# A change to a kernel

A Trainium2 kernel in raw Bass. Each change is traced through the code before it is run; then its result is given, and at the end why.

## The inputs

The reference program's inputs, by name, type and shape:

~~~text
x: float32 [64, 128, 384]
adj: int32 [64, 128, 128]
L0_gnn_W1: float32 [384, 384]
L0_gnn_b1: float32 [384]
L0_gnn_W2: float32 [384, 384]
L0_gnn_b2: float32 [384]
L0_gnn_W3: float32 [384, 384]
L0_gnn_b3: float32 [384]
L0_gnn_W4: float32 [384, 384]
L0_gnn_b4: float32 [384]
L0_ffn_weight_t: int8 [384, 384]
L0_ffn_bias: float32 [384]
~~~

## The kernel

This version passes the check below. Parts that the changes do not touch are left out, as marked.

~~~python
from contextlib import ExitStack
import concourse.bass as bass
from concourse import mybir
ALU = mybir.AluOpType
ACT = mybir.ActivationFunctionType
AX = mybir.AxisListType
F32 = mybir.dt.float32
F16 = mybir.dt.float16
BF16 = mybir.dt.bfloat16
I32 = mybir.dt.int32
U32 = mybir.dt.uint32
EPS = 1e-5
SCALE = 28.0
NEG = -1e9
KEEP = 3e38
ACT_SCALE = 0.02
EFF_SCALE = ACT_SCALE * 0.01
MAGIC = 1.5 * 2.0**23
XS = 16.0
PS = 4096.0
DIA, NOSELF, PRIOR = range(3)
BY_Y, BY_A, BY_V = range(3)
TINY = 1e-20
class Step:
    def __init__(self, eng, value, peeled):
        self.value = value
        self.peeled = peeled
        self.plus = {k: max(0, value + k) if peeled else value + k for k in (-2, -1, 0, 1, 2)}
        if not peeled:
            for k in self.plus:
                eng.compute_val(self.plus[k])
    def __add__(self, k):
        return self.plus[k]
    def __sub__(self, k):
        return self.plus[-k]
def build(nc, x, adj, W1, b1, W2, b2, W3, b3, W4, b4, Wq, bias, out):
    B, P, D = x.shape
    G = 4
    NG = B // G
    C = D // P
    Y2 = D + 1
    assert P == 128 and D % P == 0 and B % (2 * G) == 0 and D < 512
    with ExitStack() as ctx:
        def sb(name, shape, dt=F32):
            return ctx.enter_context(nc.sbuf_tensor(name, shape, dt))
        def sem(name):
            return ctx.enter_context(nc.semaphore(name))
        def sems(name, n):
            return [sem(f"{name}{i}") for i in range(n)]
        ps = ctx.enter_context(nc.psum_tensor("ps", [P, 8, 512], F32))
        ring_w = [ps[:, 4 + i, :] for i in range(4)]
        u_bank = [ps[:, i, :].bitcast(BF16) for i in (0, 1)]
        q_bank = [ps[:, i, :] for i in (2, 1, 3)]
        pt_bank = [ps[:, i, :] for i in (3, 0)]
        ft_bank = [ps[:, i, :].bitcast(F16) for i in (0, 2)]
        gt_bank = [ps[:, i, :] for i in (2, 1)]
        xt_bank = [ps[:, i, :] for i in (0, 1, 2)]
        s_bank = ps[:, 3, :]
        w_in = sb("w_in", [P, 4, C, D + 1])
        wq_in = sb("wq_in", [P, C, D // 4], I32)
        wq = sb("wq", [P, C, D], BF16)
        b9 = sb("b9", [3 * C, P])
        bcol = sb("bcol", [P, 3, C])
        brow = sb("brow", [P, 3, D])
        bwide = sb("bwide", [P, 2, C, P])
        w4t = sb("w4t", [P, C, D])
        a32 = sb("a32", [P, C, D + 1])
        c32 = sb("c32", [P, D + 1])
        c_col = sb("c_col", [P, C])
        c_diag = sb("c_diag", [P, C, P])
        b3w4 = sb("b3w4", [P, D])
        y32 = sb("y32", [P, C, 2 * D])
        a_hi = sb("a_hi", [P, C, D], F16)
        a_lo = sb("a_lo", [P, C, D], F16)
# ... lines 75 to 85 left out
        r_k = sb("r_k", [P, 1])
        beta_s = sb("beta_s", [P, 1])
        c_s = sb("c_s", [P, C])
        k_att = sb("k_att", [P, 1])
        k_neg = sb("k_neg", [P, 1])
        neg_s = sb("neg_s", [P, 1])
        six_s = sb("six_s", [P, 1])
        k_out = sb("k_out", [P, 1])
        b34 = sb("b34", [P, D])
        mhalf = sb("mhalf", [P, G])
        x_t = sb("x_t", [P, 2, G, D])
        adj_t = sb("adj_t", [P, 2, G, P], I32)
        st1 = sb("st1", [P, G, 6])
        mv1 = sb("mv1", [P, G, 2])
        ve1 = sb("ve1", [P, G])
        rs1 = sb("rs1", [P, G])
        mr1 = sb("mr1", [P, G])
        nm1 = sb("nm1", [P, G])
        xn = sb("xn", [P, G, D])
        xb = sb("xb", [P, 2, G, D])
        xt_hi = sb("xt_hi", [P, 2, C, G * P], F16)
        xt_lo = sb("xt_lo", [P, 2, C, G * P], F16)
        q_hi = sb("q_hi", [P, C, G * P], F16)
        q_lo = sb("q_lo", [P, C, G * P], F16)
        y_hi = sb("y_hi", [P, 2, G, 2 * D + 2], F16)
        y_lo = sb("y_lo", [P, 2, G, 2 * D + 2], F16)
        keep0 = sb("keep0", [P, 2, G, P])
        keep1 = sb("keep1", [P, G, P])
        bound = sb("bound", [P, 2, G, P])
        masked = sb("masked", [P, 3, G, P])
        mx = sb("mx", [P, 2, G])
        mx_prior = sb("mx_prior", [P, G])
        rsum_hl = sb("rsum_hl", [P, G])
        r2 = sb("r2", [P, G])
        attmax = sb("attmax", [P, 2, G])
        ebias = sb("ebias", [P, 3, G])
        allm = sb("allm", [P, G])
        ex = sb("ex", [P, 3, G, P])
        esum = sb("esum", [P, 3, G])
        rsum = sb("rsum", [P, 3, G])
        rr = sb("rr", [P, G])
        u = sb("u", [P, G, P])
        fexp = sb("fexp", [P, G, P])
        f2 = sb("f2", [P, G, P])
        fsum = sb("fsum", [P, G])
        rf = sb("rf", [P, G])
        fn = sb("fn", [P, G, P])
        pn = sb("pn", [P, G, P])
        f_hl = sb("f_hl", [P, 2, G, P], F16)
        ft_hl = sb("ft_hl", [P, 2, G, P], F16)
# ... lines 136 to 138 left out
        gt_lo = sb("gt_lo", [P, G * P], F16)
        x1 = sb("x1", [P, 2, G, D])
        st2 = sb("st2", [P, G, 6])
        mv2 = sb("mv2", [P, G, 2])
# ... lines 143 to 149 left out
        o_t = flat_w[:, 0:2 * G * D].rearrange("p (s g d) -> p s g d", s=2, g=G)
# ... lines 151 to 181 left out
            sem(n) for n in ("st1_done", "mv1_done", "ve1_done", "rs1_done", "mr1_done", "nm1_done"))
        xn_done = sem("xn_done")
        xb_done = sem("xb_done")
        xt_ps = sems("xt_ps", C)
        xt_hi_done = sems("xt_hi_done", C)
        xt_lo_done = sems("xt_lo_done", C)
        y_ps = sems("y_ps", 2 * G)
        y_hi_done = sems("y_hi_done", 2 * G)
        y_lo_done = sems("y_lo_done", 2 * G)
        q_ps = sems("q_ps", C)
        q_hi_done = sems("q_hi_done", C)
        q_lo_done = sems("q_lo_done", C)
        s_ps = sem("s_ps")
        keep_done = sem("keep_done")
        bound_done = sem("bound_done")
        masked_done, mx_done, rhl_done, r2_done, attmax_done, ebias_done = (
            sem(n) for n in ("masked_done", "mx_done", "rhl_done", "r2_done", "attmax_done", "ebias_done"))
        scores_read = sem("scores_read")
        mx_prior_done = sem("mx_prior_done")
        pbias_done = sem("pbias_done")
        ex_done = sems("ex_done", 3)
        rsum_done = sem("rsum_done")
        rsum2_done = sem("rsum2_done")
        rr_done = sem("rr_done")
        u_done = sem("u_done")
        fexp_done = sem("fexp_done")
        f2_done = sem("f2_done")
        rf_done = sem("rf_done")
        fn_done = sem("fn_done")
        pn_done = sem("pn_done")
        f_hi_done = sem("f_hi_done")
        f_lo_done = sem("f_lo_done")
# ... lines 214 to 233 left out
        x1b_done = sem("x1b_done")
# ... lines 235 to 238 left out
        def steps(eng, step):
            for t in range(4):
                step(Step(eng, t, True), t % 2, t >= 1, t >= 2)
            with eng.Fori(0, (NG - 6) // 2) as i:
                for half in (0, 1):
                    step(Step(eng, 2 * i + (4 + half), False), half, True, True)
            step(Step(eng, NG - 2, True), NG % 2, True, True)
        def last(eng):
            return [Step(eng, NG + k, True) for k in (-1, 0, 1)]
        def slot_count(t, half, ahead):
            odd = (half + ahead) % 2
            if t.peeled:
                return 16 * ((t.value + ahead - odd) // 2 + 1)
            return (t.value + (ahead - odd + 2)) * 8
        block = ctx.enter_context(nc.Block())
        @block.sync
        def _(sp):
            def load_x(t, half, ahead):
                g, slot = t.value + ahead, (half + ahead) % 2
                sp.dma_start(x_t[:, slot], x_dram[g] if isinstance(g, int) else
                             x_dram[bass.ds(g, 1)].rearrange("k n g d -> (k n) g d")
                             ).then_inc(x_loaded[slot], 16)
            def load_adj(t, half, ahead):
                g, slot = t.value + ahead, (half + ahead) % 2
                sp.dma_start(adj_t[:, slot], adj_dram[g] if isinstance(g, int) else
                             adj_dram[bass.ds(g, 1)].rearrange("k n g m -> (k n) g m")
                             ).then_inc(adj_loaded[slot], 16)
            def load(t, half, ahead):
                load_x(t, half, ahead)
                load_adj(t, half, ahead)
            def load_w(n, w):
                sp.dma_start(w_in[:, n, :, 0:D], w.rearrange("(c p) d -> p c d", p=P)
                             ).then_inc(w_loaded[n], 16)
# ... lines 272 to 284 left out
            def step(t, half, b, c):
                if not (t.peeled and t.value + 2 >= NG):
                    sp.wait_ge(xb_done, t + 1)
                    sp.wait_ge(keep_done, t + 1)
                    sp.wait_ge(masked_done, t + 1)
                    load(t, half, 2)
                if c:
                    g = t.value - 2
                    for i in range(G):
                        sp.wait_ge(out_done[i], t - 1)
                    dst = out_dram[g] if isinstance(g, int) else \
                        out_dram[bass.ds(g, 1)].rearrange("k n g d -> (k n) g d")
                    sp.dma_start(dst, o_t[:, half]).then_inc(stored[half], 16)
            def finish():
                for g in (NG - 3, NG - 2):
                    for i in range(G):
                        sp.wait_ge(out_done[i], g + 1)
                    sp.dma_start(out_dram[g], o_t[:, g % 2]).then_inc(stored[g % 2], 16)
                for i in range(G):
                    sp.wait_ge(out_done[i], NG)
                    sp.dma_start(out_dram[NG - 1, :, i], o_t[:, 1, i]).then_inc(stored[1], 16)
                sp.wait_ge(stored[0], 16 * (NG // 2))
                sp.wait_ge(stored[1], 16 * (NG // 2 + G - 1))
# ... lines 308 to 310 left out
        def _(pe):
            def prep():
                bank = [0]
                def take():
                    i = bank[0]
                    if i >= 8:
                        pe.wait_ge(prep_sb, i - 7)
                    bank[0] += 1
                    return ps[:, i % 8, :]
                def summed(acc, width, stationary, moving):
                    for k in range(C):
                        mm = pe.matmul(acc[:, 0:width], stationary(k), moving(k),
                                       start=(k == 0), stop=(k == C - 1))
                    mm.then_inc(prep_pe, 1)
# ... lines 325 to 353 left out
            def product(acc, pairs, opens=True, closes=True):
                for n, (st, mv) in enumerate(pairs):
                    mm = pe.matmul(acc, st, mv, start=(opens and n == 0), stop=(closes and n == len(pairs) - 1))
                return mm
            def transpose_x(chunk):
                for i in range(G):
                    mm = pe.transpose(xt_bank[chunk][:, P * i:P * (i + 1)],
                                      xn[:, i, P * chunk:P * (chunk + 1)], ident[:])
                mm.then_inc(xt_ps[chunk], 1)
            def y_unit(half, n):
                i, second = divmod(n, 2)
                lo, hi = (D, D + Y2) if second else (0, D)
                cols, rows = slice(lo, hi), slice(P * i, P * (i + 1))
                pairs = []
                for k in range(C):
                    pairs += [(xt_hi[:, half, k, rows], yw_hi[:, k, cols]),
                              (xt_hi[:, half, k, rows], yw_lo[:, k, cols]),
                              (xt_lo[:, half, k, rows], yw_hi[:, k, cols])]
                product(ring_w[n % 4][:, 0:hi - lo], pairs).then_inc(y_ps[n], 1)
            def q_unit(half, j):
                cols = slice(P * j, P * (j + 1))
                pairs = []
                for k in range(C):
                    pairs += [(a_hi[:, k, cols], xt_hi[:, half, k, :]), (a_hi[:, k, cols], xt_lo[:, half, k, :]),
                              (a_lo[:, k, cols], xt_hi[:, half, k, :])]
                product(q_bank[j], pairs).then_inc(q_ps[j], 1)
            def z_unit(i):
                product(ring_w[i][:, 0:D], [(xqt[:, i, k, :], wq[:, k, :]) for k in range(C)]
                        ).then_inc(z_ps[i], 1)
            def o_pairs(half, i):
                rows = slice(P * i, P * (i + 1))
                ys = 1 - half
                one, two = slice(0, D), slice(D, 2 * D)
                return ([(ft_hl[:, 0, i, :], y_hi[:, ys, i, one]), (ft_hl[:, 0, i, :], y_lo[:, ys, i, one]),
                         (ft_hl[:, 1, i, :], y_hi[:, ys, i, one])],
                        [(gt_hi[:, rows], y_hi[:, ys, i, two]), (gt_hi[:, rows], y_lo[:, ys, i, two]),
                         (gt_lo[:, rows], y_hi[:, ys, i, two])])
            def o_unit(half, i):
                f_pairs, pf_pairs = o_pairs(half, i)
                product(ring_w[i][:, 0:D], f_pairs + pf_pairs).then_inc(o_ps[i], 1)
            def transposes_x(t, b):
                pe.wait_ge(xn_done, t + 2)
                pe.wait_ge(ft_done, t + 0)
                transpose_x(0)
                pe.wait_ge(q_lo_done[1], t + 1)
                transpose_x(1)
                if b:
                    pe.wait_ge(gt_lo_done, t + 0)
                else:
                    pe.wait_ge(q_lo_done[0], t + 1)
                transpose_x(2)
            def quantised_t(h):
                for i in range(2):
                    for k in range(C):
                        mm = pe.transpose(u_bank[h][:, P * (C * i + k):P * (C * i + k + 1)],
                                          xq[:, 2 * h + i, P * k:P * (k + 1)], identb[:])
                mm.then_inc(xqt_ps[h], 1)
            def p_t(t, late=0):
                pe.wait_ge(pn_done, t + 0)
                for i in range(G):
                    mm = pe.transpose(pt_bank[late][:, P * i:P * (i + 1)], pn[:, i, :], ident[:])
                mm.then_inc(pt_ps, 1)
            def f_t(t, late=0):
                pe.wait_ge(f_lo_done, t + 0)
                for h in range(2):
                    for i in range(G):
                        mm = pe.transpose(ft_bank[late][:, P * (G * h + i):P * (G * h + i + 1)],
                                          f_hl[:, h, i, :], ident16[:])
                mm.then_inc(ft_ps, 1)
            def pf_t(t, late=0):
                pe.wait_ge(pt_lo_done, t + 0)
                for i in range(G):
                    rows = slice(P * i, P * (i + 1))
                    mm = product(gt_bank[late][:, rows], [
                        (f_hl[:, 0, i, :], pt_hi[:, rows]), (f_hl[:, 0, i, :], pt_lo[:, rows]),
                        (f_hl[:, 1, i, :], pt_hi[:, rows])])
                mm.then_inc(gt_ps, 1)
            def scores(t, half):
                pe.wait_ge(q_lo_done[2], t + 1)
                for i in range(G):
                    rows = slice(P * i, P * (i + 1))
                    pairs = []
                    for k in range(C):
                        pairs += [(q_hi[:, k, rows], xt_hi[:, half, k, rows]),
                                  (q_hi[:, k, rows], xt_lo[:, half, k, rows]),
                                  (q_lo[:, k, rows], xt_hi[:, half, k, rows])]
                    mm = product(s_bank[:, rows], pairs)
                mm.then_inc(s_ps, 1)
# ... lines 442 to 468 left out
            def z_units(t, units):
                for n in units:
                    pe.wait_ge(xqt_done[n // 2], t - 1)
                    pe.wait_ge(y_lo_done[4 + n], t + 1)
                    z_unit(n)
            def o_units(t, half, c):
                pe.wait_ge(ft_done, t + 0)
                pe.wait_ge(gt_lo_done, t + 0)
                pe.wait_ge(y_lo_done[2 * G - 1], t + 0)
                for n in range(G):
                    if c:
                        pe.wait_ge(out_done[n], t - 1)
                    else:
                        pe.wait_ge(y_lo_done[4 + n], t + 1)
                    o_unit(half, n)
            def step(t, half, b, c):
                ys_and_q0(t, half, b, c)
                if c:
                    if t.peeled and t.value == 2:
                        pe.wait_ge(wq_ready, 1)
                    z_units(t, range(G))
                if b:
                    pe.wait_ge(scores_read, t + 0)
                    p_t(t)
                    if c:
                        pe.wait_ge(xqt_done[0], t - 1)
                    f_t(t)
                pe.wait_ge(xqt_done[1], t - 1)
                q_unit(half, 1)
                if b:
                    pe.wait_ge(q_lo_done[0], t + 1)
                    pf_t(t)
                pe.wait_ge(pt_lo_done, t + 0)
                q_unit(half, 2)
                transposes_x(t, b)
                if b:
                    o_units(t, half, c)
                scores(t, half)
            def finish():
# ... lines 508 to 510 left out
                q_unit(1, 1)
                pe.wait_ge(scores_read, t + 0)
                q_unit(1, 2)
                pe.wait_ge(xqt_done[0], t - 1)
# ... lines 515 to 557 left out
        def _(act):
# ... lines 559 to 563 left out
                def copy(dst):
                    acc = ps[:, n[0] % 8, 0:dst.shape[-1]]
                    act.wait_ge(prep_pe, n[0] + 1)
                    n[0] += 1
                    nc.scalar.activation(dst, acc, ACT.Copy).then_inc(prep_sb, 1)
# ... lines 569 to 598 left out
            def bounds(t, half):
                act.wait_ge(keep_done, t + 1)
                act.wait_ge(scores_read, t + 0)
                nc.scalar.activation(bound[:, 0], keep0[:, half], ACT.Identity, bias=neg_s[:], scale=KEEP)
                nc.scalar.activation(bound[:, 1], keep1[:], ACT.Identity, bias=neg_s[:],
                                     scale=KEEP).then_inc(bound_done, 1)
            def y_high(t, half, n):
                i, second = divmod(n, 2)
                lo, hi = (D, D + Y2) if second else (0, D)
                act.wait_ge(y_ps[n], t + 1)
                nc.scalar.activation(y_hi[:, half, i, lo:hi], ring_w[n % 4][:, 0:hi - lo],
                                     ACT.Copy).then_inc(y_hi_done[n], 1)
            def exps(t, kind):
                for i in range(G):
                    ins = nc.scalar.activation(ex[:, kind, i], masked[:, kind, i], ACT.Exp,
                                               bias=ebias[:, kind, i:i + 1], scale=k_att[:],
                                               accum_out=esum[:, kind, i:i + 1])
                ins.then_inc(ex_done[kind], 1)
            def exps_att(t, kind):
                act.wait_ge(ebias_done, t + 0)
                ex_used, esum_used = {DIA: (u_done, rsum2_done), NOSELF: (pn_done, rsum_done)}[kind]
                act.wait_ge(ex_used, t - 1)
                act.wait_ge(esum_used, t - 1)
                exps(t, kind)
            def xt_high(t, half):
                act.wait_ge(s_ps, t + 0)
                for k in range(C):
                    act.wait_ge(xt_ps[k], t + 2)
                    nc.scalar.activation(xt_hi[:, 1 - half, k, :], xt_bank[k], ACT.Copy
                                         ).then_inc(xt_hi_done[k], 1)
            def q_high(t, j):
                act.wait_ge(q_ps[j], t + 1)
                if j == 0:
                    act.wait_ge(s_ps, t + 0)
                nc.scalar.activation(q_hi[:, j, :], q_bank[j], ACT.Identity,
                                     bias=c_s[:, j:j + 1]).then_inc(q_hi_done[j], 1)
            def exp_fused(t):
                act.wait_ge(u_done, t + 0)
                act.wait_ge(rr_done, t + 0)
                act.wait_ge(f2_done, t - 1)
                for i in range(G):
                    ins = nc.scalar.activation(fexp[:, i], u[:, i], ACT.Exp, scale=rr[:, i:i + 1])
                ins.then_inc(fexp_done, 1)
            def exp_prior(t):
                act.wait_ge(pbias_done, t + 1)
                act.wait_ge(u_done, t + 0)
                act.wait_ge(rsum2_done, t + 0)
                exps(t, PRIOR)
            def norm50(half, graphs, closes=True):
                for i in graphs:
                    ins = nc.scalar.activation(v2[:, i], x1[:, half, i], ACT.Identity,
                                               bias=nm2[:, i:i + 1], scale=rs2[:, i:i + 1])
                if closes:
                    ins.then_inc(v2_done, 1)
            def quantised_sb(t):
                act.wait_ge(z_ps[G - 1], t - 2)
                for h in range(2):
                    act.wait_ge(xqt_ps[h], t - 1)
                    nc.scalar.activation(
                        xqt[:, 2 * h:2 * h + 2].rearrange("p g c m -> p (g c m)"),
                        u_bank[h][:, 0:2 * D], ACT.Copy).then_inc(xqt_done[h], 1)
            def f_high(t):
                act.wait_ge(fn_done, t + 0)
                act.wait_ge(gt_ps, t - 1)
                act.wait_ge(ft_ps, t - 1)
                nc.scalar.activation(f_hl[:, 0], fn[:], ACT.Copy, scale=PS).then_inc(f_hi_done, 1)
            def p_t_high(t, late=0):
                act.wait_ge(pt_ps, t + 0)
                nc.scalar.activation(pt_hi[:], pt_bank[late], ACT.Copy, scale=PS).then_inc(pt_hi_done, 1)
            def f_t_sb(t, late=0):
                act.wait_ge(ft_ps, t + 0)
                act.wait_ge(o_ps[G - 1], t - 1)
                nc.scalar.activation(ft_hl[:].rearrange("p h g m -> p (h g m)"),
                                     ft_bank[late], ACT.Copy).then_inc(ft_done, 1)
            def pf_t_high(t, late=0):
                act.wait_ge(gt_ps, t + 0)
                nc.scalar.activation(gt_hi[:], gt_bank[late], ACT.Copy, scale=1.0 / PS
                                     ).then_inc(gt_hi_done, 1)
            def to_q0(t, half, b, c):
                act.wait_ge(o_ps[G - 1], t - 1)
                y_high(t, half, 0)
                if c:
                    act.wait_ge(nm2_done, t - 1)
                    act.wait_ge(xq_done, t - 2)
                    norm50(half, range(G))
                y_high(t, half, 1)
                y_high(t, half, 2)
                if b:
                    exps_att(t, DIA)
                y_high(t, half, 3)
                y_high(t, half, 4)
                if b:
                    exps_att(t, NOSELF)
                y_high(t, half, 5)
                if b:
                    exp_fused(t)
                if c:
                    quantised_sb(t)
                y_high(t, half, 6)
                y_high(t, half, 7)
                if b:
                    f_high(t)
                q_high(t, 0)
                bounds(t, half)
            def step(t, half, b, c):
                to_q0(t, half, b, c)
                if b:
                    p_t_high(t)
                    f_t_sb(t)
                q_high(t, 1)
                if b:
                    pf_t_high(t)
                q_high(t, 2)
                xt_high(t, half)
                exp_prior(t)
# ... lines 714 to 743 left out
        def _(dve):
            chained = [0]
            def chain(ins):
                chained[0] += 1
                ins.then_inc(prep_chain, 1)
                dve.wait_ge(prep_chain, chained[0])
            def stats1(t, half, ahead, i):
                if i == 0:
                    dve.wait_ge(nm1_done, t + ahead)
                    dve.wait_ge(x_loaded[(half + ahead) % 2], slot_count(t, half, ahead))
                ins = nc.vector.bn_stats(st1[:, i], x_t[:, (half + ahead) % 2, i])
                if i == G - 1:
                    ins.then_inc(st1_done, 1)
            def means1(t, ahead):
                dve.wait_ge(ident_ready, 1)
                dve.wait_ge(st1_done, t + (ahead + 1))
                for i in range(G):
                    ins = nc.vector.bn_aggr(mv1[:, i], st1[:, i])
                ins.then_inc(mv1_done, 1)
            def keeps(t, half):
                dve.wait_ge(adj_loaded[half], slot_count(t, half, 0))
                dve.wait_ge(bound_done, t + 0)
                nc.vector.tensor_scalar(keep0[:, half], adj_t[:, half], 0.0, None, ALU.not_equal)
                nc.vector.tensor_scalar(keep1[:], adj_t[:, half], 1.0, None, ALU.not_equal
                                        ).then_inc(keep_done, 1)
            def prep():
                chain(nc.vector.memset(mhalf[:], -0.5))
                def greatest(n, src):
                    return nc.vector.tensor_reduce(wmax[:, n:n + 1], src, AX.X, ALU.max,
                                                   apply_absolute_value=True)
# ... lines 774 to 777 left out
                for n, src in enumerate((0, 2)):
                    nc.vector.tensor_copy(bwide[:, n], bcol[:, src].rearrange("p (c o) -> p c o", o=1)
                                          .to_broadcast([P, C, P])).then_inc(bwide_ready, 1)
                first = Step(dve, 0, True)
                for i in range(G):
                    stats1(first, 0, 0, i)
                means1(first, 0)
                for i in range(C):
                    dve.wait_ge(prep_sb, 2 + 2 * C + i)
                    ins = greatest(C + i, y32[:, i, D:2 * D])
                ins.then_inc(y_max_ready, 1)
                def scales(lo, hi):
                    chain(nc.vector.tensor_scalar(top[:, lo:hi], top[:, lo:hi], TINY, None, ALU.max))
                    chain(nc.vector.tensor_scalar(pow2[:, lo:hi].bitcast(U32), top[:, lo:hi].bitcast(U32),
                                                  0x7F800000, None, ALU.bitwise_and))
                    chain(nc.vector.reciprocal(rpow2[:, lo:hi], pow2[:, lo:hi]))
                    return nc.vector.tensor_scalar(w_scale[:, lo:hi], rpow2[:, lo:hi], 4.0, None, ALU.mult)
# ... lines 795 to 797 left out
                for i in range(C):
                    dve.wait_ge(yw_hi_ready, i + 1)
                    ins = nc.vector.scalar_tensor_tensor(
                        yw_lo[:, i, 0:2 * D], y32[:, i], w_scale[:, BY_Y:BY_Y + 1], yw_hi[:, i, 0:2 * D],
                        ALU.mult, ALU.subtract)
                ins.then_inc(yw_ready, 1)
                for i in range(C):
                    dve.wait_ge(prep_sb, 2 + 3 * C + i)
# ... lines 806 to 837 left out
                chain(nc.vector.tensor_tensor(b34[:], b3w4[:], brow[:, 0, :], ALU.add))
                nc.vector.tensor_tensor(b34[:], b34[:], brow[:, 1, :], ALU.add).then_inc(b34_ready, 1)
                dve.wait_ge(scales_ready, 1)
            def a_low():
                dve.wait_ge(a_hi_ready, 1)
                nc.vector.scalar_tensor_tensor(a_lo[:], a32[:, :, 0:D], w_scale[:, BY_A:BY_A + 1], a_hi[:],
                                               ALU.mult, ALU.subtract).then_inc(a_ready, 1)
            def y_low(t, half, n):
                i, second = divmod(n, 2)
                lo, hi = (D, D + Y2) if second else (0, D)
                dve.wait_ge(y_hi_done[n], t + 1)
                nc.vector.tensor_tensor(y_lo[:, half, i, lo:hi], ring_w[n % 4][:, 0:hi - lo],
                                        y_hi[:, half, i, lo:hi], ALU.subtract).then_inc(y_lo_done[n], 1)
            def final(t, half, n):
                dve.wait_ge(z_ps[n], t - 1)
                nc.vector.scalar_tensor_tensor(o_t[:, half, n], ring_w[n][:, 0:D], EFF_SCALE,
                                               o_t[:, half, n], ALU.mult, ALU.add).then_inc(out_done[n], 1)
            def x1_rows(t, half, n):
                dve.wait_ge(o_ps[n], t + 0)
                nc.vector.scalar_tensor_tensor(x1[:, 1 - half, n], ring_w[n][:, 0:D], k_out[:],
                                               xb[:, 1 - half, n], ALU.mult, ALU.add).then_inc(x1_done[n], 1)
            def row_stats(t, prev, n, closes=False):
                dve.wait_ge(x1_done[n], t + 0)
                ins = nc.vector.bn_stats(st2[:, n], x1[:, prev, n])
                if closes:
                    ins.then_inc(st2_done, 1)
            def q_low(t, j):
                dve.wait_ge(q_hi_done[j], t + 1)
                nc.vector.scalar_tensor_tensor(q_lo[:, j, :], q_bank[j], c_s[:, j:j + 1],
                                               q_hi[:, j, :], ALU.add, ALU.subtract).then_inc(q_lo_done[j], 1)
            def xt_low(t, half):
                for k in range(C):
                    dve.wait_ge(xt_hi_done[k], t + 2)
                    nc.vector.tensor_tensor(xt_lo[:, 1 - half, k, :], xt_bank[k],
                                            xt_hi[:, 1 - half, k, :], ALU.subtract
                                            ).then_inc(xt_lo_done[k], 1)
            def row_terms(t, prev):
                dve.wait_ge(ebias_done, t - 1)
                nc.vector.tensor_tensor(rsum_hl[:], y_hi[:, prev, :, 2 * D], y_lo[:, prev, :, 2 * D],
                                        ALU.add).then_inc(rhl_done, 1)
                dve.wait_ge(rhl_done, t + 0)
                nc.vector.scalar_tensor_tensor(r2[:], rsum_hl[:], r_k[:], beta_s[:].to_broadcast([P, G]),
                                               ALU.mult, ALU.add).then_inc(r2_done, 1)
            def masked_scores(t, prev, between=None):
                row_terms(t, prev)
                dve.wait_ge(s_ps, t + 0)
                dve.wait_ge(ex_done[DIA], t - 1)
                dve.wait_ge(ex_done[NOSELF], t - 1)
                sc = s_bank.rearrange("p (g m) -> p g m", g=G)
                nc.vector.tensor_tensor(masked[:, DIA], sc, bound[:, 0], ALU.min)
                nc.vector.tensor_tensor(masked[:, NOSELF], sc, bound[:, 1], ALU.min
                                        ).then_inc(scores_read, 1)
                if between:
                    between()
                dve.wait_ge(scores_read, t + 0)
                nc.vector.tensor_reduce(mx[:], masked[:, DIA:NOSELF + 1], AX.X, ALU.max).then_inc(mx_done, 1)
                dve.wait_ge(r2_done, t + 0)
                dve.wait_ge(mx_done, t + 0)
                r2_twice = r2[:].rearrange("p (o g) -> p o g", o=1).to_broadcast([P, 2, G])
                nc.vector.scalar_tensor_tensor(attmax[:], mx[:], k_att[:], r2_twice, ALU.mult, ALU.add
                                               ).then_inc(attmax_done, 1)
                dve.wait_ge(attmax_done, t + 0)
                nc.vector.tensor_tensor(ebias[:, DIA:NOSELF + 1], r2_twice, attmax[:], ALU.subtract
                                        ).then_inc(ebias_done, 1)
            def prior(t, half):
                dve.wait_ge(bound_done, t + 1)
                dve.wait_ge(ex_done[PRIOR], t + 0)
                nc.vector.scalar_tensor_tensor(masked[:, PRIOR], adj_t[:, half], six_s[:], bound[:, 0],
                                               ALU.mult, ALU.min).then_inc(masked_done, 1)
                dve.wait_ge(masked_done, t + 1)
                nc.vector.tensor_reduce(mx_prior[:], masked[:, PRIOR], AX.X, ALU.max
                                        ).then_inc(mx_prior_done, 1)
                dve.wait_ge(mx_prior_done, t + 1)
                nc.vector.tensor_tensor(allm[:], mx_prior[:], neg_s[:].to_broadcast([P, G]), ALU.is_le)
                nc.vector.tensor_tensor(ebias[:, PRIOR], mx_prior[:], k_neg[:].to_broadcast([P, G]), ALU.mult
                                        ).then_inc(pbias_done, 1)
            def clip(graphs):
                lo, hi = graphs
                nc.vector.tensor_scalar(v2[:, lo:hi], v2[:, lo:hi], 127.0, -128.0, ALU.min, ALU.max
                                        ).then_inc(vc_done, 1)
            def quantise(graphs):
                lo, hi = graphs
                nc.vector.tensor_scalar(xq[:, lo:hi], v2[:, lo:hi], MAGIC, -MAGIC, ALU.add, ALU.add
                                        ).then_inc(xq_done, 1)
            def sums_dia_prior(t):
                dve.wait_ge(ex_done[DIA], t + 0)
                dve.wait_ge(ex_done[PRIOR], t + 0)
                dve.wait_ge(fexp_done, t - 1)
                nc.vector.reciprocal(rsum[:, DIA], esum[:, DIA])
                nc.vector.reciprocal(rsum[:, PRIOR], esum[:, PRIOR]).then_inc(rsum2_done, 1)
            def sums_product(t):
                dve.wait_ge(rsum2_done, t + 0)
                nc.vector.tensor_tensor(rr[:], rsum[:, DIA], rsum[:, PRIOR], ALU.mult).then_inc(rr_done, 1)
            def sums_noself(t):
                dve.wait_ge(ex_done[NOSELF], t + 0)
                dve.wait_ge(pn_done, t - 1)
                nc.vector.reciprocal(rsum[:, NOSELF], esum[:, NOSELF]).then_inc(rsum_done, 1)
            def fusion(t, prev):
                dve.wait_ge(fexp_done, t + 0)
                dve.wait_ge(fn_done, t - 1)
                for i in range(G):
                    ins = nc.vector.scalar_tensor_tensor(f2[:, i], keep0[:, prev, i], allm[:, i:i + 1],
                                                         fexp[:, i], ALU.max, ALU.mult,
                                                         accum_out=fsum[:, i:i + 1])
                ins.then_inc(f2_done, 1)
                dve.wait_ge(f2_done, t + 0)
                nc.vector.reciprocal(rf[:], fsum[:]).then_inc(rf_done, 1)
            def f_low(t):
                dve.wait_ge(f_hi_done, t + 0)
                nc.vector.scalar_tensor_tensor(f_hl[:, 1], fn[:], PS, f_hl[:, 0], ALU.mult,
                                               ALU.subtract).then_inc(f_lo_done, 1)
            def p_t_low(t, late=0):
                dve.wait_ge(pt_hi_done, t + 0)
                nc.vector.scalar_tensor_tensor(pt_lo[:], pt_bank[late], PS, pt_hi[:], ALU.mult,
                                               ALU.subtract).then_inc(pt_lo_done, 1)
            def pf_t_low(t, late=0):
                dve.wait_ge(gt_hi_done, t + 0)
                nc.vector.scalar_tensor_tensor(gt_lo[:], gt_bank[late], 1.0 / PS, gt_hi[:], ALU.mult,
                                               ALU.subtract).then_inc(gt_lo_done, 1)
            def means2(count, graphs):
                dve.wait_ge(ident_ready, 1)
                dve.wait_ge(st2_done, count)
                for i in graphs:
                    ins = nc.vector.bn_aggr(mv2[:, i], st2[:, i])
                ins.then_inc(mv2_done, 1)
            def to_q0(t, half, b, c, ahead):
                prev = 1 - half
                if b:
                    masked_scores(t, prev)
                y_low(t, half, 0)
                if ahead:
                    stats1(t, half, 1, 0)
                if c:
                    dve.wait_ge(v2_done, t - 1)
                    clip((0, G))
                y_low(t, half, 1)
                if c:
                    dve.wait_ge(vc_done, t - 1)
                    dve.wait_ge(xqt_ps[1], t - 2)
                    quantise((0, G))
                y_low(t, half, 2)
                if b:
                    sums_dia_prior(t)
                y_low(t, half, 3)
                if t.peeled and t.value == 0:
                    a_low()
                if b:
                    sums_product(t)
                y_low(t, half, 4)
                keeps(t, half)
                if ahead:
                    stats1(t, half, 1, 1)
                if b:
                    sums_noself(t)
                y_low(t, half, 5)
                if ahead:
                    stats1(t, half, 1, 2)
                if b:
                    fusion(t, prev)
                if ahead:
                    stats1(t, half, 1, 3)
                y_low(t, half, 6)
                y_low(t, half, 7)
                if ahead:
                    means1(t, 1)
                if b:
                    f_low(t)
                q_low(t, 0)
            def step(t, half, b, c):
                prev = 1 - half
                to_q0(t, half, b, c, True)
                if c:
                    dve.wait_ge(x1b_done, t - 1)
                    final(t, half, 0)
                    final(t, half, 1)
                if b:
                    p_t_low(t)
                if c:
                    final(t, half, 2)
                    final(t, half, 3)
                prior(t, half)
                q_low(t, 1)
                if b:
                    pf_t_low(t)
                q_low(t, 2)
                xt_low(t, half)
                if b:
                    dve.wait_ge(xb_done, t + 0)
                    dve.wait_ge(ve2_done, t - 1)
                    dve.wait_ge(mr2_done, t - 1)
                    x1_rows(t, half, 0)
                    x1_rows(t, half, 1)
                    row_stats(t, prev, 0)
                    x1_rows(t, half, 2)
                    row_stats(t, prev, 1)
                    x1_rows(t, half, 3)
                    row_stats(t, prev, 2)
                    row_stats(t, prev, 3, True)
                    means2(t + 0, range(G))
            def finish():
# ... lines 1038 to 1042 left out
                p_t_low(t, 1)
                dve.wait_ge(x1b_done, t - 1)
                masked_scores(t1, 1, lambda: pf_t_low(t, 1))
                dve.wait_ge(xb_done, t + 0)
                dve.wait_ge(ve2_done, t - 1)
                dve.wait_ge(mr2_done, t - 1)
# ... lines 1049 to 1067 left out
                pf_t_low(t1, 1)
                dve.wait_ge(xb_done, t1 + 0)
                dve.wait_ge(ve2_done, t1 - 1)
                dve.wait_ge(mr2_done, t1 - 1)
# ... lines 1072 to 1086 left out
                for h in range(2):
# ... lines 1088 to 1091 left out
                    quantise((2 * h, 2 * h + 2))
                    dve.wait_ge(x1b_done, t1 - 1)
                    final(t1, 0, 2 * h)
                    final(t1, 0, 2 * h + 1)
                for n in range(G):
                    dve.wait_ge(x1b_done, t2 - 1 + n // 2)
                    final(t2, 1, n)
            prep()
# ... lines 1100 to 1102 left out
        def _(pool):
            nc.gpsimd.memset(ident[:], 0.0).then_inc(ident_zero, 1)
            pool.wait_ge(ident_zero, 1)
            nc.gpsimd.affine_select(out=ident[:], in_=ident[:], compare_op=ALU.not_equal, fill=1.0, base=0,
                                    pattern=[[-1, P]], channel_multiplier=1).then_inc(ident_ready, 1)
            def norm_coefficients(mv, ve, rs, mr, nm, mv_done, ve_done, rs_done, mr_done, nm_done, scale,
                                  count, graphs=(0, G)):
                cols = slice(*graphs)
                pool.wait_ge(ident_ready, 1)
                pool.wait_ge(mv_done, count)
                nc.gpsimd.tensor_scalar(ve[:, cols], mv[:, cols, 1], scale**-2, EPS * scale**-2, ALU.mult, ALU.add
                                        ).then_inc(ve_done, 1)
                pool.wait_ge(ve_done, count)
                nc.gpsimd.tensor_tensor(rs[:, cols], ve[:, cols], mhalf[:, cols], ALU.pow).then_inc(rs_done, 1)
                pool.wait_ge(rs_done, count)
                nc.gpsimd.tensor_tensor(mr[:, cols], mv[:, cols, 0], rs[:, cols], ALU.mult).then_inc(mr_done, 1)
                pool.wait_ge(ident_ready, 1)
                pool.wait_ge(mr_done, count)
                nc.gpsimd.tensor_scalar(nm[:, cols], mr[:, cols], -1.0, 0.0, ALU.mult, ALU.add).then_inc(nm_done, 1)
            def coefficients1(t, ahead):
                norm_coefficients(mv1, ve1, rs1, mr1, nm1, mv1_done, ve1_done, rs1_done, mr1_done, nm1_done, XS,
                                  t + (ahead + 1))
            def normalise(t, half, ahead):
                pool.wait_ge(ident_ready, 1)
                pool.wait_ge(nm1_done, t + (ahead + 1))
                for k in range(C):
                    pool.wait_ge(xt_ps[k], t + ahead)
                for i in range(G):
                    ins = nc.gpsimd.tensor_scalar(xn[:, i], x_t[:, (half + ahead) % 2, i], rs1[:, i:i + 1],
                                                  nm1[:, i:i + 1], ALU.mult, ALU.add)
                ins.then_inc(xn_done, 1)
            def coefficients2(t, count, graphs):
                pool.wait_ge(ident_ready, 1)
                pool.wait_ge(v2_done, t - 2)
                norm_coefficients(mv2, ve2, rs2, mr2, nm2, mv2_done, ve2_done, rs2_done, mr2_done, nm2_done,
                                  1.0 / ACT_SCALE, count, graphs)
            def x1_bias(half, graphs):
                lo, hi = graphs
                nc.gpsimd.tensor_tensor(
                    o_t[:, half, lo:hi], x1[:, half, lo:hi], brow[:, 2, :].rearrange("p (o d) -> p o d", o=1)
                    .to_broadcast([P, hi - lo, D]), ALU.add).then_inc(x1b_done, 1)
            def exps_product(t):
                pool.wait_ge(ex_done[DIA], t + 0)
                pool.wait_ge(ex_done[PRIOR], t + 0)
                pool.wait_ge(fexp_done, t - 1)
                nc.gpsimd.tensor_tensor(u[:], ex[:, DIA], ex[:, PRIOR], ALU.mult).then_inc(u_done, 1)
            def p_norm(t):
                pool.wait_ge(rsum_done, t + 0)
                pool.wait_ge(pt_ps, t - 1)
                nc.gpsimd.tensor_tensor(pn[:], ex[:, NOSELF], rsum[:, NOSELF].rearrange("p (g o) -> p g o", o=1)
                                        .to_broadcast([P, G, P]), ALU.mult).then_inc(pn_done, 1)
            def f_norm(t):
                pool.wait_ge(rf_done, t + 0)
                pool.wait_ge(f_lo_done, t - 1)
                nc.gpsimd.tensor_tensor(fn[:], f2[:], rf[:].rearrange("p (g o) -> p g o", o=1)
                                        .to_broadcast([P, G, P]), ALU.mult).then_inc(fn_done, 1)
            def x_bias(t, half):
                for n in range(G):
                    pool.wait_ge(x1_done[n], t - 1)
                nc.gpsimd.tensor_tensor(
                    xb[:, half], x_t[:, half], b34[:].rearrange("p (o d) -> p o d", o=1)
                    .to_broadcast([P, G, D]), ALU.add).then_inc(xb_done, 1)
            def to_f(t, half, b, c):
                if c:
                    coefficients2(t, t - 1, (0, G))
                    if not (t.peeled and t.value < 4):
                        pool.wait_ge(stored[half], slot_count(t, half, -4))
                    x1_bias(half, (0, G))
                if b:
                    exps_product(t)
                    p_norm(t)
                    f_norm(t)
            def step(t, half, b, c):
                to_f(t, half, b, c)
                coefficients1(t, 1)
                normalise(t, half, 1)
                x_bias(t, half)
# ... lines 1180 to 1197 left out
            nc.gpsimd.partition_all_reduce(wmax_all[:, 0:2 * C], wmax[:, 0:2 * C], P,
                                           bass.bass_isa.ReduceOp.max).then_inc(y_max_shared, 1)
            normalise(Step(pool, 0, True), 0, 0)
            pool.wait_ge(a_max_ready, 1)
            nc.gpsimd.partition_all_reduce(wmax_all[:, 2 * C:], wmax[:, 2 * C:], P,
                                           bass.bass_isa.ReduceOp.max).then_inc(a_max_shared, 1)
            pool.wait_ge(b34_ready, 1)
            steps(pool, step)
            finish()
_INS = ['x', 'adj', 'L0_gnn_W1', 'L0_gnn_b1', 'L0_gnn_W2', 'L0_gnn_b2', 'L0_gnn_W3', 'L0_gnn_b3',
        'L0_gnn_W4', 'L0_gnn_b4', 'L0_ffn_weight_t', 'L0_ffn_bias']
def kernel(**inputs):
# ... lines 1210 to 1214 left out
    for name in _INS:
# ... lines 1216 to 1219 left out
        args.append(nc.dram_tensor(name, a.shape, mybir.dt.from_np(a.dtype), kind="ExternalInput").ap())
    args.append(nc.dram_tensor("out", arrays["x"].shape, F32, kind="ExternalOutput").ap())
# ... lines 1222 to 1225 left out
~~~

## The check

Each version is built for the chip and then run in the instruction-level simulator with its race detector on. The run must end, and the outputs must be finite and agree with the reference within bounds. A version can fail by a data race, a semaphore race, a deadlock, NaN or inf, wrong values, a read of memory that it has not written, or a refusal by the build. The simulator fills memory that was never written with NaN and refuses most reads of bytes that still belong to an earlier tile.

## Change 1, to the kernel above

~~~diff
--- before.py
+++ after.py
@@ -56,6 +56,11 @@
         gt_bank = [ps[:, i, :] for i in (2, 1)]
         xt_bank = [ps[:, i, :] for i in (0, 1, 2)]
         s_bank = ps[:, 3, :]
+        spare = ps[:, 4, 400:512]
+        mx = spare[:, 0:2 * G].rearrange("p (k g) -> p k g", k=2)
+        attmax = spare[:, 2 * G:4 * G].rearrange("p (k g) -> p k g", k=2)
+        r2 = spare[:, 4 * G:5 * G]
+        mx_prior = spare[:, 5 * G:6 * G]
         w_in = sb("w_in", [P, 4, C, D + 1])
         wq_in = sb("wq_in", [P, C, D // 4], I32)
         wq = sb("wq", [P, C, D], BF16)
@@ -113,11 +118,7 @@
         keep1 = sb("keep1", [P, G, P])
         bound = sb("bound", [P, 2, G, P])
         masked = sb("masked", [P, 3, G, P])
-        mx = sb("mx", [P, 2, G])
-        mx_prior = sb("mx_prior", [P, G])
         rsum_hl = sb("rsum_hl", [P, G])
-        r2 = sb("r2", [P, G])
-        attmax = sb("attmax", [P, 2, G])
         ebias = sb("ebias", [P, 3, G])
         allm = sb("allm", [P, G])
         ex = sb("ex", [P, 3, G, P])
@@ -876,7 +877,7 @@
                 nc.vector.tensor_tensor(rsum_hl[:], y_hi[:, prev, :, 2 * D], y_lo[:, prev, :, 2 * D],
                                         ALU.add).then_inc(rhl_done, 1)
                 dve.wait_ge(rhl_done, t + 0)
-                nc.vector.scalar_tensor_tensor(r2[:], rsum_hl[:], r_k[:], beta_s[:].to_broadcast([P, G]),
+                nc.vector.scalar_tensor_tensor(r2, rsum_hl[:], r_k[:], beta_s[:].to_broadcast([P, G]),
                                                ALU.mult, ALU.add).then_inc(r2_done, 1)
             def masked_scores(t, prev, between=None):
                 row_terms(t, prev)
@@ -890,14 +891,14 @@
                 if between:
                     between()
                 dve.wait_ge(scores_read, t + 0)
-                nc.vector.tensor_reduce(mx[:], masked[:, DIA:NOSELF + 1], AX.X, ALU.max).then_inc(mx_done, 1)
+                nc.vector.tensor_reduce(mx, masked[:, DIA:NOSELF + 1], AX.X, ALU.max).then_inc(mx_done, 1)
                 dve.wait_ge(r2_done, t + 0)
                 dve.wait_ge(mx_done, t + 0)
-                r2_twice = r2[:].rearrange("p (o g) -> p o g", o=1).to_broadcast([P, 2, G])
-                nc.vector.scalar_tensor_tensor(attmax[:], mx[:], k_att[:], r2_twice, ALU.mult, ALU.add
+                r2_twice = r2.rearrange("p (o g) -> p o g", o=1).to_broadcast([P, 2, G])
+                nc.vector.scalar_tensor_tensor(attmax, mx, k_att[:], r2_twice, ALU.mult, ALU.add
                                                ).then_inc(attmax_done, 1)
                 dve.wait_ge(attmax_done, t + 0)
-                nc.vector.tensor_tensor(ebias[:, DIA:NOSELF + 1], r2_twice, attmax[:], ALU.subtract
+                nc.vector.tensor_tensor(ebias[:, DIA:NOSELF + 1], r2_twice, attmax, ALU.subtract
                                         ).then_inc(ebias_done, 1)
             def prior(t, half):
                 dve.wait_ge(bound_done, t + 1)
@@ -905,11 +906,11 @@
                 nc.vector.scalar_tensor_tensor(masked[:, PRIOR], adj_t[:, half], six_s[:], bound[:, 0],
                                                ALU.mult, ALU.min).then_inc(masked_done, 1)
                 dve.wait_ge(masked_done, t + 1)
-                nc.vector.tensor_reduce(mx_prior[:], masked[:, PRIOR], AX.X, ALU.max
+                nc.vector.tensor_reduce(mx_prior, masked[:, PRIOR], AX.X, ALU.max
                                         ).then_inc(mx_prior_done, 1)
                 dve.wait_ge(mx_prior_done, t + 1)
-                nc.vector.tensor_tensor(allm[:], mx_prior[:], neg_s[:].to_broadcast([P, G]), ALU.is_le)
-                nc.vector.tensor_tensor(ebias[:, PRIOR], mx_prior[:], k_neg[:].to_broadcast([P, G]), ALU.mult
+                nc.vector.tensor_tensor(allm[:], mx_prior, neg_s[:].to_broadcast([P, G]), ALU.is_le)
+                nc.vector.tensor_tensor(ebias[:, PRIOR], mx_prior, k_neg[:].to_broadcast([P, G]), ALU.mult
                                         ).then_inc(pbias_done, 1)
             def clip(graphs):
                 lo, hi = graphs
@@ -1137,15 +1138,16 @@
                 norm_coefficients(mv2, ve2, rs2, mr2, nm2, mv2_done, ve2_done, rs2_done, mr2_done, nm2_done,
                                   1.0 / ACT_SCALE, count, graphs)
             def x1_bias(half, graphs):
-                lo, hi = graphs
-                nc.gpsimd.tensor_tensor(
-                    o_t[:, half, lo:hi], x1[:, half, lo:hi], brow[:, 2, :].rearrange("p (o d) -> p o d", o=1)
-                    .to_broadcast([P, hi - lo, D]), ALU.add).then_inc(x1b_done, 1)
+                for i in range(*graphs):
+                    ins = nc.gpsimd.tensor_tensor(o_t[:, half, i], x1[:, half, i], brow[:, 2, :], ALU.add)
+                ins.then_inc(x1b_done, 1)
             def exps_product(t):
                 pool.wait_ge(ex_done[DIA], t + 0)
                 pool.wait_ge(ex_done[PRIOR], t + 0)
                 pool.wait_ge(fexp_done, t - 1)
-                nc.gpsimd.tensor_tensor(u[:], ex[:, DIA], ex[:, PRIOR], ALU.mult).then_inc(u_done, 1)
+                for i in range(G):
+                    ins = nc.gpsimd.tensor_tensor(u[:, i], ex[:, DIA, i], ex[:, PRIOR, i], ALU.mult)
+                ins.then_inc(u_done, 1)
             def p_norm(t):
                 pool.wait_ge(rsum_done, t + 0)
                 pool.wait_ge(pt_ps, t - 1)
@@ -1159,9 +1161,9 @@
             def x_bias(t, half):
                 for n in range(G):
                     pool.wait_ge(x1_done[n], t - 1)
-                nc.gpsimd.tensor_tensor(
-                    xb[:, half], x_t[:, half], b34[:].rearrange("p (o d) -> p o d", o=1)
-                    .to_broadcast([P, G, D]), ALU.add).then_inc(xb_done, 1)
+                for i in range(G):
+                    ins = nc.gpsimd.tensor_tensor(xb[:, half, i], x_t[:, half, i], b34[:], ALU.add)
+                ins.then_inc(xb_done, 1)
             def to_f(t, half, b, c):
                 if c:
                     coefficients2(t, t - 1, (0, G))
~~~

### Trace

1. The diff in order.
 - New views `spare = ps[:, 4, 400:512]`. From it come `mx` (columns 400..407), `attmax` (408..415), `r2` (416..419) and `mx_prior` (420..423) with G = 4. All lie in PSUM bank 4.
 - The four SBUF tensors of the same names are removed.
 - `row_terms`: `r2` is now a PSUM output.
 - `masked_scores`: `mx`, `attmax` and `r2_twice` are PSUM operands; semaphores `mx_done`, `r2_done`, `attmax_done` and `ebias_done` are unchanged.
 - `prior`: `mx_prior` is a PSUM output and input; `mx_prior_done` and `pbias_done` are unchanged.
 - `x1_bias`, `exps_product`, `x_bias`: one Pool instruction over its graphs becomes one per graph, with the increment on the last; `x1b_done`, `u_done` and `xb_done`.

2. Names and shapes. `spare` is 112 columns wide, and 6·G = 24 of them are used. `q_bank` and `xt_bank` have three entries and are indexed by chunk, and `D < 512` with D a multiple of 128, so C = 3 and D = 384 at most. The `mx` view is [P, 2, 4], the same as before. The uses without `[:]` work on access patterns. Each new name is written before it is read: `r2` in `row_terms`, `mx` by the reduce, `attmax` by the next instruction, `mx_prior` in `prior`. No unwritten read shows here.

3. Do the bytes overlap with `ring_w[0]`, which is `ps[:, 4, :]`? The `y_unit` write is `ring_w[n % 4][:, 0:hi - lo]`; for odd n the width is Y2 = 385, for even n 384. Units 0 and 4 use bank 4 at columns 0..383. `z_unit(0)` and `o_unit(half, 0)` use 0..383. Column 400 is above all of these. The bytes are disjoint. Prep uses `ps[:, i % 8, :]` with every bank, but its contents are consumed before the steps use these values; its left-out part cannot be checked fully.

4. Do the written-bits matter? A `start=True` matmul into bank 4 clears bits over the whole bank, not data. VectorE values at columns 400..423 therefore keep their contents, and no matmul accumulates there. This suspicion closes.

5. Is each new operand legal for its engine? All four tensors are fp32, so VectorE may write them to PSUM. Pool never touches them: `coefficients`, `p_norm`, `f_norm` and `x_bias` name other tensors. ScalarE reads `ebias`, which stays in SBUF.
 The `attmax` instruction is `scalar_tensor_tensor(attmax, mx, k_att[:], r2_twice, ...)`: `mx` and `r2_twice` are both tensor inputs from PSUM. The `ebias` instruction is `tensor_tensor(..., r2_twice, attmax, ALU.subtract)`: again two. The Trainium skill's PSUM page says that a VectorE instruction may take at most one tensor input from PSUM, and that given two the second reads as zeros with no error reported. On the chip this gives attmax = k_att·mx + 0 and ebias = r2 − 0, so the softmax shift is lost. The page describes no refusal, so the build is not shown to stop here.

6. Does anything separate TensorE and VectorE on bank 4? Bank 4 is now used by VectorE at times that the old semaphores did not cover. The first accesses per step t with b set are:
 - VectorE: `row_terms` writes `r2`, then after `s_ps >= t` and `scores_read >= t` come the write of `mx`, the read of `mx` and `r2` with the write of `attmax`, and the read for `ebias`. All of this is before `y_low(t, half, 0)`.
 - TensorE: `ys_and_q0(t, ...)` comes first in its step, with `y_unit(half, 0)` writing bank 4. Its body is left out.
 - ScalarE: `y_high(t, half, 0)` reads bank 4 after `y_ps[0] >= t + 1` and `o_ps[3] >= t - 1`.

7. First trip with b: t = 1. TensorE ends step 0 with `scores(0)`, which brings `s_ps` to 1, and goes on to the y units of step 1. VectorE passes `s_ps >= 1` at about the same moment and works through the masked minimums and the `mx`, `attmax` and `ebias` chain. One guard would make TensorE's y unit 0 wait for `ebias_done >= 1` or something after it. In `step`, the printed waits on TensorE show `scores_read` only before `p_t(t)`, after the y and q0 units and the z units. `ebias_done` is waited on in the printed code only in `exps_att` on ScalarE and `row_terms` on VectorE. The earlier tensors gave no reason for such a wait, and the diff adds none.

8. The ScalarE side of a step is visible in full. At t = 1, `to_q0` runs `act.wait_ge(o_ps[G - 1], 0)` and then `y_high(1, half, 0)`, with `y_ps[0] >= 2`. `ebias_done` is waited on only later, in `exps_att(t, DIA)`. So ScalarE's read of `ring_w[0]` can overlap VectorE's write of `mx` or `attmax`, unless `y_ps[0]` itself carries an order from VectorE's `ebias`. VectorE issues `mx` after `scores_read`, and the masked writes before it are two [P, 512] instructions, so overlap is plausible as well as unordered.

9. Middle trip t = 4. At the end of step 3 VectorE finished `x1_rows` on `ring_w`, so TensorE's y unit 0 may depend on `x1_done[0]` reaching 3. That precedes VectorE's `row_terms(4)` and orders nothing after it. `z_unit(0)`, also in bank 4, waits on `y_lo_done[4]`, which comes after `ebias` on VectorE, so that one is ordered. The last step NG − 1 runs through `finish`, which is partly left out; no more is claimed of it.

10. `prior` and bank 4. `mx_prior` is written after `final(t, half, 3)`, and `z_ps[0]` has been met by then. The next TensorE writer of bank 4 is `o_unit(half, 0)`, behind `gt_lo_done >= t`. `pf_t_low(t)` follows `prior` on VectorE, which is issued in order but whose increments come at completion, so `mx_prior` is ordered for c steps. At t = 0 there are no o units, and y unit 0 of step 1 comes behind `scores(0)`, which waits on `q_lo_done[2]`, issued after `prior`. This place closes.

11. Is disjoint column use an excuse? The Trainium skill's PSUM page states that two engines on one bank and quadrant at once collide even at disjoint columns, reads included, and that PSUM has to be guarded by bank and quadrant. All 128 partitions are used on both sides, so the quadrants coincide. The suspicion holds.

12. Pool hunks. `x1_bias` splits into one disjoint write per graph, with `x1b_done` on the last. Graph i is elementwise within each partition, so each Q7 core reads only its own partitions, and each core takes its instructions in order. Completion of the last on all eight cores then covers the earlier ones. `exps_product` keeps its three waits and `x_bias` keeps its `x1_done` waits. Counts stay one per call. These are harmless.

13. Weighing. Two faults stand: the doubled PSUM inputs of step 5, which would spoil values without an error on the chip, and the unguarded bank 4 of steps 7 and 8. The bank conflict is met first, in the first step with b set, well before any output is compared. A refusal of the doubled PSUM input at build would precede it, but the stated behaviour is silent. The forecast is a data race in the form of a PSUM bank conflict.

Verdict before the run: it fails with a data race (chance of passing: 5 in 100).

### Result

The version was refused by the build.

~~~text
AssertionError: scalar_tensor_tensor: in0 and in1 cannot both be in PSUM; an instruction reads at most one non-scalar input from PSUM (copy one to SBUF first)
  line 242, in steps: step(Step(eng, t, True), t % 2, t >= 1, t >= 2)
  line 1009, in step: to_q0(t, half, b, c, True)
  line 967, in to_q0: masked_scores(t, prev)
  line 898, in masked_scores: nc.vector.scalar_tensor_tensor(attmax, mx, k_att[:], r2_twice, ALU.mult, ALU.add
~~~

## Trying a fix

Step 5 found this fault: line 898 of the message is the `attmax` instruction, whose `in0` and `in1` are `mx` and `r2_twice`, both in PSUM; the `ebias` pair is the same slip. With `r2` in SBUF both pairs are legal. The unguarded bank of steps 7 and 8 is mended too.

~~~diff
--- before.py
+++ after.py
@@ -57,8 +57,8 @@
         xt_bank = [ps[:, i, :] for i in (0, 1, 2)]
         s_bank = ps[:, 3, :]
-        spare = ps[:, 4, 400:512]
+        spare = ps[:, 3, 400:512]
         mx = spare[:, 0:2 * G].rearrange("p (k g) -> p k g", k=2)
         attmax = spare[:, 2 * G:4 * G].rearrange("p (k g) -> p k g", k=2)
-        r2 = spare[:, 4 * G:5 * G]
+        r2 = sb("r2", [P, G])[:]
         mx_prior = spare[:, 5 * G:6 * G]
         w_in = sb("w_in", [P, 4, C, D + 1])
@@ -501,4 +501,5 @@
                     pf_t(t)
                 pe.wait_ge(pt_lo_done, t + 0)
+                pe.wait_ge(pbias_done, t + 1)
                 q_unit(half, 2)
                 transposes_x(t, b)
@@ -512,4 +513,5 @@
                 q_unit(1, 1)
                 pe.wait_ge(scores_read, t + 0)
+                pe.wait_ge(pbias_done, t + 1)
                 q_unit(1, 2)
                 pe.wait_ge(xqt_done[0], t - 1)
~~~

Each VectorE instruction now has one PSUM tensor input. In bank 3, `mx` and `attmax` follow the score reads, and `p_t` follows `ebias_done` through `pn_done`. The `pbias_done` waits keep `q_unit` 2 behind `mx_prior`. The main risk is the left-out VectorE `finish`: if `prior` comes there after `q_low(t, 2)`, the new wait deadlocks. The order in `step` makes that unlikely. Chance of passing: 82 in 100.

The patched version passed the check.

The run confirms that the build accepts the patched operands and that the two new waits on `pbias_done` do not deadlock; the patched version was not run on a chip. The patch cures the fault. Of the VectorE instructions on these values each has at most one PSUM tensor input, not always one: the one that writes `r2` and the two reduces have none. The patch gives up `r2` in PSUM and the overlap of `q_unit` 2 with `prior`. The wait in `finish` rested on a guess at the left-out order of `prior`. The move to bank 3 was not tested alone.

## Why change 1 failed

The rule that decides the case is the builder's: an instruction reads at most one non-scalar input from PSUM. It comes from the message, and the Trainium skill's PSUM page gives the same limit for VectorE. In the kernel before the change all four values were SBUF tensors, so no instruction on them had a PSUM input at all.

On a chip. The build refuses this version, so no program exists and nothing reaches a chip.

The trace in hindsight. Step 5 found both illegal pairs and the limit, then went wrong with "The page describes no refusal, so the build is not shown to stop here." That a chip reads the second input as zeros with no error does not show that the builder accepts the operands, and the check names a refusal by the build among the ways to fail. Step 13 granted that a refusal would precede the race, but set it aside as "the stated behaviour is silent" and forecast a data race. The operand check runs as the instruction is built, while a race needs a finished program. The printed code and the check do not say that the builder tests this rule; the message does.

The unguarded bank 4 of steps 7, 8 and 11 is a second suspicion, which no run tested. In the failing version `ebias_done` is waited on in the printed code only by `exps_att` and `row_terms`, but `ys_and_q0` is left out. The patched version keeps these values out of bank 4. Its `mx` and `attmax` lie in bank 3, where `p_t(t)` comes after `ebias_done` by way of `ex_done[NOSELF]`, `rsum_done` and `pn_done`; its `mx_prior` is kept from `q_unit` 2 by `pbias_done`.

To carry over. When a change moves small VectorE temporaries from SBUF to PSUM, list the tensor inputs of every instruction that reads them and look for two in PSUM. Rank such an illegal operand as a build refusal, ahead of any race that needs a run.
